# A crossbar transpose of one gathered embedding block, issued from the sync queue into a new SBUF tile

A Trainium2 kernel in raw Bass, reviewed for correctness before it was run.

## The reference

~~~python
import numpy as np
import jax
import jax.numpy as jnp
def _softmax(x, axis=-1):
    return jax.nn.softmax(x, axis=axis)
def _gelu(x):
    return jax.nn.gelu(x, approximate=True)
def _silu(x):
    return jax.nn.silu(x)
def _sigmoid(x):
    return jax.nn.sigmoid(x)
def _layernorm(x, axis=-1, eps=1e-05):
    m = jnp.mean(x, axis=axis, keepdims=True)
    v = jnp.var(x, axis=axis, keepdims=True)
    return (x - m) / jnp.sqrt(v + eps)
def _scatter_add(tgt, idx, src, axis=0):
    return tgt.at[idx].add(src)
def _segment_sum(src, seg, n):
    return jax.ops.segment_sum(src, seg, n)
kernel_name = 'mk_dlrm_tower_d1_rec_r8_2b36f3'
def setup_inputs(seed: int=0):
    np.random.seed(seed)
    _w = jnp.asarray
    def _rec_inputs():
        import jax
        import jax.numpy as jnp
        _tk = jax.random.key(seed)
        dense_ctx = jax.random.normal(jax.random.fold_in(_tk, 190), (2048, 16), jnp.float32)
        ids = jnp.stack([jax.random.randint(jax.random.fold_in(_tk, 200 + f), (2048,), 0, v, jnp.int32) for f, v in enumerate([1250, 12500, 1000, 12500, 1250, 1250, 12500, 12500, 1000, 12500, 1250, 12500, 1250, 12500, 1000, 1000])], axis=1)
        tbl_0 = 0.05 * jax.random.normal(jax.random.fold_in(_tk, 500 + 0), (1250, 256), jnp.float32)
        tbl_1 = 0.05 * jax.random.normal(jax.random.fold_in(_tk, 500 + 1), (12500, 256), jnp.float32)
        tbl_2 = 0.05 * jax.random.normal(jax.random.fold_in(_tk, 500 + 2), (1000, 256), jnp.float32)
        tbl_3 = 0.05 * jax.random.normal(jax.random.fold_in(_tk, 500 + 3), (12500, 256), jnp.float32)
        tbl_4 = 0.05 * jax.random.normal(jax.random.fold_in(_tk, 500 + 4), (1250, 256), jnp.float32)
        tbl_5 = 0.05 * jax.random.normal(jax.random.fold_in(_tk, 500 + 5), (1250, 256), jnp.float32)
        tbl_6 = 0.05 * jax.random.normal(jax.random.fold_in(_tk, 500 + 6), (12500, 256), jnp.float32)
        tbl_7 = 0.05 * jax.random.normal(jax.random.fold_in(_tk, 500 + 7), (12500, 256), jnp.float32)
        tbl_8 = 0.05 * jax.random.normal(jax.random.fold_in(_tk, 500 + 8), (1000, 256), jnp.float32)
        tbl_9 = 0.05 * jax.random.normal(jax.random.fold_in(_tk, 500 + 9), (12500, 256), jnp.float32)
        tbl_10 = 0.05 * jax.random.normal(jax.random.fold_in(_tk, 500 + 10), (1250, 256), jnp.float32)
        tbl_11 = 0.05 * jax.random.normal(jax.random.fold_in(_tk, 500 + 11), (12500, 256), jnp.float32)
        tbl_12 = 0.05 * jax.random.normal(jax.random.fold_in(_tk, 500 + 12), (1250, 256), jnp.float32)
        tbl_13 = 0.05 * jax.random.normal(jax.random.fold_in(_tk, 500 + 13), (12500, 256), jnp.float32)
        tbl_14 = 0.05 * jax.random.normal(jax.random.fold_in(_tk, 500 + 14), (1000, 256), jnp.float32)
        tbl_15 = 0.05 * jax.random.normal(jax.random.fold_in(_tk, 500 + 15), (1000, 256), jnp.float32)
        _rk = jax.random.fold_in(_tk, 7)
        W_top1 = 0.125 * jax.random.normal(jax.random.fold_in(_tk, 801), (64, 512), jnp.float32)
        W_top2 = 0.0441942 * jax.random.normal(jax.random.fold_in(_tk, 802), (512, 256), jnp.float32)
        W_top3 = 0.0625 * jax.random.normal(jax.random.fold_in(_tk, 803), (256, 1), jnp.float32)
        b_top1 = jnp.zeros((512,), jnp.float32)
        b_top2 = jnp.zeros((256,), jnp.float32)
        return (dense_ctx, ids, tbl_0, tbl_1, tbl_2, tbl_3, tbl_4, tbl_5, tbl_6, tbl_7, tbl_8, tbl_9, tbl_10, tbl_11, tbl_12, tbl_13, tbl_14, tbl_15, W_top1, b_top1, W_top2, b_top2, W_top3)
    dense_ctx, ids, tbl_0, tbl_1, tbl_2, tbl_3, tbl_4, tbl_5, tbl_6, tbl_7, tbl_8, tbl_9, tbl_10, tbl_11, tbl_12, tbl_13, tbl_14, tbl_15, W_top1, b_top1, W_top2, b_top2, W_top3 = _rec_inputs()
    def _L0_rec_setup():
        import jax, jax.numpy as jnp
        import numpy as np
        B, F, E = (512, 16, 256)
        N_LAYERS = 3
        key = jax.random.key(seed)
        k1, k2, k3 = jax.random.split(key, 3)
        x = jax.random.normal(k1, (B, F, E), dtype=jnp.float32)
        Ws = jax.random.normal(k2, (N_LAYERS, F, F * F), dtype=jnp.float32) * 0.05
        bs = jax.random.normal(k3, (N_LAYERS, F), dtype=jnp.float32) * 0.05
        return {'x': x, 'Ws': Ws, 'bs': bs}
    _L0_rec_all = _L0_rec_setup()
    _L0_rec_in = {k: v for k, v in _L0_rec_all.items() if k in ('Ws', 'bs')}
    del _L0_rec_all
    return {'dense_ctx': dense_ctx, 'ids': ids, 'tbl_0': tbl_0, 'tbl_1': tbl_1, 'tbl_2': tbl_2, 'tbl_3': tbl_3, 'tbl_4': tbl_4, 'tbl_5': tbl_5, 'tbl_6': tbl_6, 'tbl_7': tbl_7, 'tbl_8': tbl_8, 'tbl_9': tbl_9, 'tbl_10': tbl_10, 'tbl_11': tbl_11, 'tbl_12': tbl_12, 'tbl_13': tbl_13, 'tbl_14': tbl_14, 'tbl_15': tbl_15, 'W_top1': W_top1, 'b_top1': b_top1, 'W_top2': W_top2, 'b_top2': b_top2, 'W_top3': W_top3, 'L0_rec_Ws': _L0_rec_in['Ws'], 'L0_rec_bs': _L0_rec_in['bs']}
def reference(dense_ctx, ids, tbl_0, tbl_1, tbl_2, tbl_3, tbl_4, tbl_5, tbl_6, tbl_7, tbl_8, tbl_9, tbl_10, tbl_11, tbl_12, tbl_13, tbl_14, tbl_15, W_top1, b_top1, W_top2, b_top2, W_top3, L0_rec_Ws, L0_rec_bs):
    import jax
    import jax.numpy as jnp
    def _L0_rec_ref(x, Ws, bs):
        import jax, jax.numpy as jnp
        import numpy as np
        B, F, E = (512, 16, 256)
        N_LAYERS = 3
        B_, F_, E_ = x.shape
        n_layers = Ws.shape[0]
        xk = x
        outs = []
        for i in range(n_layers):
            z = jnp.einsum('bfe,bge->bfge', x, xk).reshape(B_, F_ * F_, E_)
            z = jnp.swapaxes(z, 1, 2)
            z = jnp.einsum('bcl,oc->bol', z, Ws[i]) + bs[i][None, :, None]
            z = jax.nn.relu(z)
            z = jnp.sum(z, axis=-1)
            outs.append(z)
            xk = jnp.broadcast_to(z[:, :, None], (B_, F_, E_))
        return jnp.concatenate(outs, axis=1)
    e = jnp.stack([tbl_0[ids[:, 0]], tbl_1[ids[:, 1]], tbl_2[ids[:, 2]], tbl_3[ids[:, 3]], tbl_4[ids[:, 4]], tbl_5[ids[:, 5]], tbl_6[ids[:, 6]], tbl_7[ids[:, 7]], tbl_8[ids[:, 8]], tbl_9[ids[:, 9]], tbl_10[ids[:, 10]], tbl_11[ids[:, 11]], tbl_12[ids[:, 12]], tbl_13[ids[:, 13]], tbl_14[ids[:, 14]], tbl_15[ids[:, 15]]], axis=1)
    z = _L0_rec_ref(e, L0_rec_Ws, L0_rec_bs)
    z = z.reshape(z.shape[0], -1)
    h = jnp.concatenate([z, dense_ctx], axis=1)
    h = jnp.maximum(h @ W_top1 + b_top1, 0.0)
    h = jnp.maximum(h @ W_top2 + b_top2, 0.0)
    y = h @ W_top3
    return y
_drawn_inputs = setup_inputs
def setup_inputs(seed=0):
    import zlib
    import numpy as np
    out = dict(_drawn_inputs(seed))
    spreads = {'b_top1': (0.0, 2.0), 'b_top2': (0.0, 2.0)}
    factors = {'dense_ctx': 8.0}
    for name, (base, spread) in spreads.items():
        noise = np.random.default_rng([zlib.crc32(name.encode()), seed]).standard_normal(out[name].shape)
        drawn = base * np.exp(spread * noise) if base else spread * noise
        out[name] = jnp.asarray(drawn.astype(out[name].dtype))
    for name, factor in factors.items():
        out[name] = (out[name] * factor).astype(out[name].dtype)
    return out
~~~

## The kernel before

This version passed the check below.

Parts that the change does not touch are left out, as marked.

~~~python
from contextlib import ExitStack
import numpy as np
import concourse.bass as bass
from concourse import mybir
FP32 = mybir.dt.float32
BF16 = mybir.dt.bfloat16
INT32 = mybir.dt.int32
UINT32 = mybir.dt.uint32
ALU = mybir.AluOpType
ACT = mybir.ActivationFunctionType
AX = mybir.AxisListType
VOCABS = [1250, 12500, 1000, 12500, 1250, 1250, 12500, 12500, 1000, 12500, 1250, 12500, 1250, 12500, 1000, 1000]
P = 128
BATCH = 2048
F = 16
E = 256
EC = E // P
ROWS = P // F
TILES = BATCH // ROWS
PAIR = 2
STEPS = TILES // PAIR
GROUPS = BATCH // P
PER = STEPS // GROUPS
TILES_G = PAIR * PER
BLOCKS = PAIR * EC * ROWS
WRAP = F + F // 2
SHIFTS = F // 2
PAIRS = SHIFTS * F + F // 2
SUM_COLS = PAIR * PAIRS
POOL_BLOCKS = 2
VECTOR_BLOCKS = BLOCKS - POOL_BLOCKS
J = 4
R = P // J
G4 = F // 4
DENSE = 16
HID1, HID2 = 512, 256
H1, H2 = HID1 // P, HID2 // P
EMB_RING = 8
EMB_T_RING = 16
PRODS_RING = 3
PT_RING = 2
LEAD = 4
HALF_G = 2
TURNS = G4 // HALF_G
PROJ, Z0_FIN, TURN_P, Z0_DIAG, Z0_SUM = 11, 9, 12, 9, 10
Z_BUILD = (11, 16)
ROUNDS = (12, 16)
FOLD = (14, 19)
REDUCE = (16, 20)
RELU_ADD = 19
Z_T, HIDDEN1, HIDDEN2, OUTPUT = 21, 23, (25, 28), 31
LAST, PREV = GROUPS - 1, GROUPS - 2
ROUND_AT = {PER * g + ROUNDS[k] + q: (k, g, q) for g in range(GROUPS) for k in range(2) for q in range(TURNS)
            if PER * g + ROUNDS[k] + q < STEPS}
END_ROUNDS = [(0, LAST, 0), (1, PREV, 0), (0, LAST, 1), (1, PREV, 1), (1, LAST, 0), (1, LAST, 1)]
ROUND_NO = {of: n for n, of in enumerate([ROUND_AT[s] for s in sorted(ROUND_AT)] + END_ROUNDS)}
SIDE_ORDER = sorted([(PER * g + at, what, g) for g in range(GROUPS) for what, at in
                     (("z0", Z0_SUM), ("z_t", Z_T), ("h2a", HIDDEN2[0]), ("h2b", HIDDEN2[1]), ("y", OUTPUT))])
SIDE_AT = {s: (what, g) for s, what, g in SIDE_ORDER}
CAT = 3 * F + DENSE
PROJ_BANK, FOLD_BANK, H1_BANK = 0, (0, 1), 2
def group_at(slot, offset):
    g, rest = divmod(slot - offset, PER)
    return g if rest == 0 and 0 <= g < GROUPS else None
def at_least(eng, sem, value):
    if value > 0:
        eng.wait_ge(sem, value)
def build(nc, tables, ids_t, id_limits, ident, w_cols, biases, bias_rows, bias_parts, w_proj, own_field, row_mask,
          sample_mask, fold_sel, dense_b, w_top1, b_cols1, w_top2, b_cols2, w_top3, y_out):
    ctx = ExitStack()
    with ctx:
        def sb(name, shape, dt=FP32):
            return ctx.enter_context(nc.sbuf_tensor(name, shape, dt))
        def ps(name, shape):
            return ctx.enter_context(nc.psum_tensor(name, shape, FP32))
        def sem(name):
            return ctx.enter_context(nc.semaphore(name))
        emb = sb("emb", [P, EMB_RING, PAIR * E])
        emb_t = sb("emb_t", [P, EMB_T_RING, BLOCKS * WRAP])
        prods = sb("prods", [P, PRODS_RING, BLOCKS * PAIRS])
        relu0 = sb("relu0", [P, 2, PAIR, PAIRS - F])
        pair_sum = sb("pair_sum", [P, 2, TILES_G])
        own0 = sb("own0", [P, 2, TILES_G, F])
        own_sum = sb("own_sum", [P, TILES_G])
        z0_rows = sb("z0_rows", [P, 2, TILES_G])
        z0_diag = sb("z0_diag", [P, P])
        z_cat = sb("z_cat", [P, GROUPS, CAT])
        z_wide = sb("z_wide", [P, 2, G4, R * 4])
        proj_b = sb("proj_b", [P, PT_RING, F * 2 * F])
        relu_k = sb("relu_k", [P, 2, TURNS, J, HALF_G, F * F])
        ids_sb = sb("ids_sb", [P, TILES], INT32)
        rows_sb = sb("rows_sb", [P, TILES], INT32)
        id_lim = sb("id_lim", [P, 2], INT32)
        id_lim_f = sb("id_lim_f", [P, 2])
        ident_sb = sb("ident_sb", [P, P])
        w_sb = sb("w_sb", [P, EC, 2, 2 * F])
        wp_sb = sb("wp_sb", [P, EC, 2 * F])
        bias_sb = sb("bias_sb", [P, 1])
        bias_in = sb("bias_in", [P, 2 * F])
        parts_sb = sb("parts_sb", [P, 3])
        bias_hi = sb("bias_hi", [P, 2 * F], BF16)
        bias_mid = sb("bias_mid", [P, 2 * F], BF16)
        bias_lo = sb("bias_lo", [P, 2 * F], BF16)
        rest_hi = sb("rest_hi", [P, 2 * F])
        rest_mid = sb("rest_mid", [P, 2 * F])
        bias_part = sb("bias_part", [P, 2, 2 * F])
        bias_wide = sb("bias_wide", [P, 2, F * F], BF16)
        ones_sb = sb("ones_sb", [P, P], BF16)
        own_sb = sb("own_sb", [P, F])
        row_sb = sb("row_sb", [P, ROWS])
        sample_sb = sb("sample_sb", [P, R])
        fold_sb = sb("fold_sb", [P, R])
        h0 = sb("h0", [P, 2, P])
        w1_sb = sb("w1_sb", [2 * CAT, HID1])
        w2_sb = sb("w2_sb", [P, H1, HID2])
        w3_sb = sb("w3_sb", [P, H2])
        b_cols = sb("b_cols", [P, H1 + H2])
        h1 = sb("h1", [P, 2, HID1])
        h2 = sb("h2", [P, 2, HID2])
        y_sb = sb("y_sb", [1, BATCH])
        turn_ps = ps("turn_ps", [P, 2, PAIR * E])
        sum_ps = ps("sum_ps", [P, 2, 512])
        outer_ps = ps("outer_ps", [P, J, 512])
        SIDE = slice(SUM_COLS + F, SUM_COLS + F + P)
        ids_in = sem("ids_in")
        consts_in = sem("consts_in")
        bias_in_done = sem("bias_in_done")
        later_in = sem("later_in")
        top_in = sem("top_in")
        setup = sem("setup")
        rows_ready = sem("rows_ready")
        ones_ready = sem("ones_ready")
        bias_ready = sem("bias_ready")
        gathered = [sem(f"gathered{j}") for j in range(EMB_RING)]
        turned = sem("turned")
        emb_t_ready = sem("emb_t_ready")
        prods_dve = sem("prods_dve")
        prods_other = [sem(f"prods_other{j}") for j in range(PRODS_RING)]
        sums_done = sem("sums_done")
        relu0_ready = sem("relu0_ready")
        own_sum_ready = sem("own_sum_ready")
        z0_ready = sem("z0_ready")
        diag_ready = sem("diag_ready")
        z0_done = sem("z0_done")
        z0_taken = sem("z0_taken")
        proj_done = sem("proj_done")
        proj_ready = sem("proj_ready")
        z_wide_ready = [sem(f"z_wide_ready{k}") for k in range(2)]
        outer_done = sem("outer_done")
        outer_relu = sem("outer_relu")
        fold_done = [sem(f"fold_done{k}") for k in range(2)]
        z_ready = [sem(f"z_ready{k}") for k in range(2)]
        z_t_done = sem("z_t_done")
        h0_ready = sem("h0_ready")
        h1_done = sem("h1_done")
        h1_ready = sem("h1_ready")
        h2_done = sem("h2_done")
        h2_ready = sem("h2_ready")
        y_done = sem("y_done")
        y_ready = sem("y_ready")
        y_stored = sem("y_stored")
        end_relu_act = sem("end_relu_act")
        end_relu_dve = sem("end_relu_dve")
        h1_ready_dve = sem("h1_ready_dve")
        N_CONSTS, N_BIAS, N_LATER, N_TOP = 3, 2, 5, 6
        N_OTHER = 3
        def wait_side(eng, slot):
            earlier = [(kind, n) for at, kind, n in SIDE_ORDER if at <= slot and (slot - at) % 2 == 0]
            if earlier:
                kind, n = earlier[-1]
                done, count = {"z0": (z0_taken, n + 1), "z_t": (h0_ready, n + 1), "h2a": (h2_ready, H2 * n + 1),
                               "h2b": (h2_ready, H2 * n + 2), "y": (y_ready, n + 1)}[kind]
                eng.wait_ge(done, count)
        def emb_blocks(k):
            return emb_t[:, k % EMB_T_RING, :].rearrange("p (n w) -> p n w", w=WRAP)
        def prod_blocks(k):
            return prods[:, k % PRODS_RING, :].rearrange("p (n k) -> p n k", k=PAIRS)
        def multiply(eng, k, b0, b1, own, done):
            x = emb_blocks(k)[:, b0:b1, :]
            step = [list(d) for d in x.ap]
            shifted = bass.AP(x.tensor, x.offset + 1, [step[0], step[1], [1, SHIFTS - 1], [1, F]])
            every = own.rearrange("p n (u f) -> p n u f", u=1).broadcast_to([P, b1 - b0, SHIFTS - 1, F])
            out = prod_blocks(k)[:, b0:b1, F:SHIFTS * F].rearrange("p n (s f) -> p n s f", f=F)
            eng.tensor_tensor(out, every, shifted, ALU.mult).then_inc(done, 1)
        block = ctx.enter_context(nc.Block())
        @block.sync
        def _(sp):
            sp.dma_start(ids_sb[:], ids_t).then_inc(ids_in, 16)
            sp.dma_start(id_lim[:], id_limits).then_inc(ids_in, 16)
            sp.dma_start(ident_sb[:], ident).then_inc(consts_in, 16)
            sp.dma_start(w_sb[:], w_cols).then_inc(consts_in, 16)
            sp.dma_start(bias_sb[:], biases).then_inc(consts_in, 16)
            sp.dma_start(bias_in[:], bias_rows).then_inc(bias_in_done, 16)
            sp.dma_start(parts_sb[:], bias_parts).then_inc(bias_in_done, 16)
            sp.dma_start(wp_sb[:], w_proj).then_inc(later_in, 16)
            sp.dma_start(own_sb[:], own_field).then_inc(later_in, 16)
            sp.dma_start(row_sb[:], row_mask).then_inc(later_in, 16)
            sp.dma_start(sample_sb[:], sample_mask).then_inc(later_in, 16)
            sp.dma_start(fold_sb[:], fold_sel).then_inc(later_in, 16)
            sp.wait_ge(gathered[2], PAIR * 16)
            sp.dma_start(z_cat[:, :, 3 * F:], dense_b).then_inc(top_in, 16)
            sp.dma_start(w1_sb[:], w_top1).then_inc(top_in, 16)
            sp.dma_start(w2_sb[:], w_top2).then_inc(top_in, 16)
            sp.dma_start(w3_sb[:], w_top3).then_inc(top_in, 16)
            sp.dma_start(b_cols[:, 0:H1], b_cols1).then_inc(top_in, 16)
            sp.dma_start(b_cols[:, H1:], b_cols2).then_inc(top_in, 16)
            sp.wait_ge(y_ready, GROUPS - 1)
            sp.dma_start(y_out, y_sb[:]).then_inc(y_stored, 16)
            sp.wait_ge(y_stored, 16)
        @block.gpsimd
        def _(pool):
            nc.gpsimd.memset(ones_sb[:], 1.0).then_inc(ones_ready, 1)
            pool.wait_ge(rows_ready, 1)
            def gather(k, t):
                if k < STEPS:
                    if t == 0:
                        at_least(pool, turned, k - EMB_RING + 1)
                    rows = rows_sb[:, PAIR * k + t:PAIR * k + t + 1].bitcast(UINT32)
                    nc.gpsimd.indirect_dma_start(
                        out=emb[:, k % EMB_RING, t * E:(t + 1) * E], out_offset=None, in_=tables,
                        in_offset=bass.IndirectOffsetOnAxis(ap=rows, axis=0)).then_inc(gathered[k % EMB_RING], 16)
            def half_shift(k):
                if k < STEPS:
                    pool.wait_ge(emb_t_ready, 2 * (k + 1))
                    at_least(pool, sums_done, k - PRODS_RING + 1)
                    x = emb_blocks(k)
                    nc.gpsimd.tensor_tensor(prod_blocks(k)[:, :, SHIFTS * F:], x[:, :, 0:SHIFTS], x[:, :, SHIFTS:F],
                                            ALU.mult).then_inc(prods_other[k % PRODS_RING], 1)
            def last_blocks(k):
                if k < STEPS:
                    multiply(nc.gpsimd, k, VECTOR_BLOCKS, BLOCKS, emb_blocks(k)[:, VECTOR_BLOCKS:, 0:F],
                             prods_other[k % PRODS_RING])
            def z0_spread(g):
                pool.wait_ge(z0_ready, g + 1)
                at_least(pool, z0_done, g)
                z = z0_rows[:, g % 2, :].rearrange("p (q j u) -> p j q u", j=J, u=1).broadcast_to([P, J, G4, ROWS])
                m = row_sb[:].rearrange("p (a b r) -> p a b r", a=1, b=1).broadcast_to([P, J, G4, ROWS])
                nc.gpsimd.tensor_tensor(z0_diag[:].rearrange("p (j q r) -> p j q r", j=J, q=G4), z, m,
                                        ALU.mult).then_inc(diag_ready, 1)
            def z_spread(k, g):
                pool.wait_ge(z0_taken if k == 0 else z_ready[0], g + 1)
                if g > 0:
                    pool.wait_ge(outer_done, ROUND_NO[k, g - 1, TURNS - 1] + 1)
                z = z_cat[:, g, k * F:(k + 1) * F].rearrange("p (q u a) -> p q u a", q=G4, u=1)
                m = sample_sb[:].rearrange("p (q r a) -> p q r a", q=1, a=1)
                nc.gpsimd.tensor_tensor(z_wide[:, k, :, :].rearrange("p q (r a) -> p q r a", a=4),
                                        z.broadcast_to([P, G4, R, 4]), m.broadcast_to([P, G4, R, 4]),
                                        ALU.mult).then_inc(z_wide_ready[k], 1)
            for k in range(LEAD):
                for t in range(PAIR):
                    gather(k, t)
            pool.wait_ge(later_in, N_LATER * 16)
            for slot in range(-1, STEPS):
                gather(slot + 1 + LEAD, 0)
                half_shift(slot + 1)
                gather(slot + 1 + LEAD, 1)
                last_blocks(slot + 1)
                if (g := group_at(slot, Z0_DIAG)) is not None:
                    z0_spread(g)
                for k in range(2):
                    if (g := group_at(slot, Z_BUILD[k])) is not None:
                        z_spread(k, g)
            z_spread(1, PREV)
        @block.vector
        def _(dve):
            dve.wait_ge(ids_in, 2 * 16)
            nc.vector.tensor_copy(id_lim_f[:], id_lim[:]).then_inc(setup, 1)
            dve.wait_ge(setup, 1)
            nc.vector.tensor_scalar(rows_sb[:], ids_sb[:], 0.0, id_lim_f[:, 0:1], ALU.max, ALU.min).then_inc(setup, 1)
            dve.wait_ge(setup, 2)
            nc.vector.tensor_scalar(rows_sb[:], rows_sb[:], id_lim_f[:, 1:2], None, ALU.add).then_inc(rows_ready, 1)
            dve.wait_ge(bias_in_done, N_BIAS * 16)
            nc.vector.tensor_copy(bias_hi[:], bias_in[:]).then_inc(setup, 1)
            dve.wait_ge(setup, 3)
            nc.vector.tensor_tensor(rest_hi[:], bias_in[:], bias_hi[:], ALU.subtract).then_inc(setup, 1)
            dve.wait_ge(setup, 4)
            nc.vector.tensor_copy(bias_mid[:], rest_hi[:]).then_inc(setup, 1)
            dve.wait_ge(setup, 5)
            nc.vector.tensor_tensor(rest_mid[:], rest_hi[:], bias_mid[:], ALU.subtract).then_inc(setup, 1)
            dve.wait_ge(setup, 6)
            nc.vector.tensor_copy(bias_lo[:], rest_mid[:]).then_inc(setup, 1)
            dve.wait_ge(setup, 7)
            nc.vector.tensor_scalar(bias_part[:, 0, :], bias_hi[:], parts_sb[:, 0:1], None, ALU.mult).then_inc(setup, 1)
            dve.wait_ge(setup, 8)
            nc.vector.scalar_tensor_tensor(out=bias_part[:, 1, :], in0=bias_mid[:], scalar=parts_sb[:, 1:2],
                                           in1=bias_part[:, 0, :], op0=ALU.mult, op1=ALU.add).then_inc(setup, 1)
            dve.wait_ge(setup, 9)
            nc.vector.scalar_tensor_tensor(out=rest_mid[:], in0=bias_lo[:], scalar=parts_sb[:, 2:3],
                                           in1=bias_part[:, 1, :], op0=ALU.mult, op1=ALU.add).then_inc(setup, 1)
            dve.wait_ge(setup, 10)
            b = rest_mid[:].rearrange("p (k u o) -> p k u o", k=2, u=1).broadcast_to([P, 2, F, F])
            nc.vector.tensor_copy(bias_wide[:].rearrange("p k (f o) -> p k f o", o=F), b).then_inc(bias_ready, 1)
            def products(k):
                if k < STEPS:
                    dve.wait_ge(emb_t_ready, 2 * (k + 1))
                    at_least(dve, sums_done, k - PRODS_RING + 1)
                    own = turn_ps[:, k % 2, :].rearrange("p (n f) -> p n f", f=F)[:, 0:VECTOR_BLOCKS, :]
                    multiply(nc.vector, k, 0, VECTOR_BLOCKS, own, prods_dve)
            def finish0(g):
                dve.wait_ge(relu0_ready, 3 * PER * (g + 1))
                nc.vector.tensor_reduce(own_sum[:], own0[:, g % 2, :, :], AX.X, ALU.add).then_inc(own_sum_ready, 1)
                dve.wait_ge(own_sum_ready, g + 1)
                at_least(dve, diag_ready, g - 1)
                nc.vector.scalar_tensor_tensor(out=z0_rows[:, g % 2, :], in0=pair_sum[:, g % 2, :], scalar=2.0,
                                               in1=own_sum[:], op0=ALU.mult, op1=ALU.add).then_inc(z0_ready, 1)
            def turn_proj(g):
                dve.wait_ge(proj_done, g + 1)
                if g >= PT_RING:
                    dve.wait_ge(outer_done, ROUND_NO[1, g - PT_RING, TURNS - 1] + 1)
                nc.vector.transpose(proj_b[:, g % PT_RING, :].rearrange("p (f m) -> p f m", f=F),
                                    outer_ps[:, PROJ_BANK, :].rearrange("p (s f) -> p f s", f=F)).then_inc(proj_ready, 1)
            def relu_add(g):
                n = ROUND_NO[1, g, 1]
                dve.wait_ge(outer_done, n + 1)
                dve.wait_ge(outer_relu, n)
                at_least(dve, fold_done[1], g)
                first, second = (relu_k[:, 1, q, :, :, :].rearrange("p j h n -> p (j h n)") for q in range(TURNS))
                nc.vector.scalar_tensor_tensor(out=second, in0=outer_ps[:].rearrange("p j n -> p (j n)"), scalar=0.0,
                                               in1=first, op0=ALU.max, op1=ALU.add).then_inc(outer_relu, 1)
            def reduce_fields(k, g):
                dve.wait_ge(fold_done[k], g + 1)
                nc.vector.tensor_reduce(z_cat[:, g, (k + 1) * F:(k + 2) * F],
                                        outer_ps[:, FOLD_BANK[k], 0:F * F].rearrange("p (f o) -> p o f", o=F),
                                        AX.X, ALU.add).then_inc(z_ready[k], 1)
            def z0_spread_last():
                dve.wait_ge(z0_ready, GROUPS)
                dve.wait_ge(z0_done, LAST)
                z = z0_rows[:, LAST % 2, :].rearrange("p (q j u) -> p j q u", j=J, u=1).broadcast_to([P, J, G4, ROWS])
                m = row_sb[:].rearrange("p (a b r) -> p a b r", a=1, b=1).broadcast_to([P, J, G4, ROWS])
                nc.vector.tensor_tensor(z0_diag[:].rearrange("p (j q r) -> p j q r", j=J, q=G4), z, m,
                                        ALU.mult).then_inc(diag_ready, 1)
            def z_spread_last(k, z):
                m = sample_sb[:].rearrange("p (q r a) -> p q r a", q=1, a=1)
                nc.vector.tensor_tensor(z_wide[:, k, :, :].rearrange("p q (r a) -> p q r a", a=4),
                                        z.rearrange("p (q u a) -> p q u a", q=G4, u=1).broadcast_to([P, G4, R, 4]),
                                        m.broadcast_to([P, G4, R, 4]), ALU.mult).then_inc(z_wide_ready[k], 1)
            def relu_half(k, g, q, src):
                dve.wait_ge(outer_done, ROUND_NO[k, g, q] + 1)
                dve.wait_ge(fold_done[k], g)
                nc.vector.tensor_scalar(relu_k[:, k, q, 2:, :, :].rearrange("p j h n -> p j (h n)"), src, 0.0, None,
                                        ALU.max).then_inc(end_relu_dve, 1)
            def relu_hidden1_odd(g, bank):
                dve.wait_ge(h1_done, g + 1)
                dve.wait_ge(h2_done, H2 * (g - 1))
                for i in (1, 3):
                    nc.vector.tensor_scalar(h1[:, g % 2, i * P:(i + 1) * P], bank[:, i // 2 * P:(i // 2 + 1) * P], b_cols[:, i:i + 1], 0.0,
                                            ALU.add, ALU.max).then_inc(h1_ready_dve, 1)
            def reduce_last(k, g, src):
                dve.wait_ge(fold_done[k], g + 1)
                nc.vector.tensor_reduce(z_cat[:, g, (k + 1) * F:(k + 2) * F], src.rearrange("p (f o) -> p o f", o=F),
                                        AX.X, ALU.add).then_inc(z_ready[k], 1)
            for slot in range(STEPS):
                products(slot)
                if (g := group_at(slot, RELU_ADD)) is not None:
                    relu_add(g)
                if (g := group_at(slot, Z0_FIN)) is not None:
                    finish0(g)
                if (g := group_at(slot, TURN_P)) is not None:
                    turn_proj(g)
                for k in range(2):
                    if (g := group_at(slot, REDUCE[k])) is not None:
                        reduce_fields(k, g)
            turn_proj(LAST)
            finish0(LAST)
            z0_spread_last()
            reduce_last(0, PREV, outer_ps[:, 1, 0:F * F])
            dve.wait_ge(z0_done, GROUPS)
            z_spread_last(0, sum_ps[:, 1, SUM_COLS:SUM_COLS + F])
            relu_half(0, LAST, 0, outer_ps[:, 2:, :])
            relu_half(1, PREV, 0, sum_ps[:])
            relu_half(0, LAST, 1, outer_ps[:, 2:, :])
            relu_half(1, PREV, 1, sum_ps[:])
            reduce_last(0, LAST, outer_ps[:, 0, 0:F * F])
            dve.wait_ge(z_ready[0], GROUPS)
            dve.wait_ge(outer_done, ROUND_NO[1, PREV, 1] + 1)
            z_spread_last(1, z_cat[:, LAST, F:2 * F])
            reduce_last(1, PREV, turn_ps[:, 0, 0:F * F])
            relu_half(1, LAST, 0, outer_ps[:, 2:, :])
            relu_half(1, LAST, 1, sum_ps[:])
            reduce_last(1, LAST, outer_ps[:, 0, 0:F * F])
            relu_hidden1_odd(PREV, outer_ps[:, 3, :])
            dve.wait_ge(z_t_done, GROUPS)
            dve.wait_ge(h1_done, LAST - 1)
            nc.vector.tensor_copy(h0[:, LAST % 2, :], sum_ps[:, 0, 0:P]).then_inc(h0_ready, 1)
            relu_hidden1_odd(LAST, sum_ps[:, 1, :])
        @block.scalar
        def _(act):
            act.wait_ge(consts_in, N_CONSTS * 16)
            nc.scalar.activation(h1[:, 0, 0:1], bias_sb[:], ACT.Relu)
            def take_turned(k):
                if k < STEPS:
                    act.wait_ge(turned, k + 1)
                    old = k - EMB_T_RING
                    at_least(act, sums_done, old + 1)
                    at_least(act, proj_done, old // PER + 1)
                    src = turn_ps[:, k % 2, :].rearrange("p (n f) -> p n f", f=F)
                    out = emb_blocks(k)
                    nc.scalar.copy(out[:, :, 0:F], src).then_inc(emb_t_ready, 1)
                    nc.scalar.copy(out[:, :, F:WRAP], src[:, :, 0:F // 2]).then_inc(emb_t_ready, 1)
            def squares(k):
                if k < STEPS:
                    act.wait_ge(emb_t_ready, 2 * (k + 1))
                    at_least(act, sums_done, k - PRODS_RING + 1)
                    nc.scalar.square(prod_blocks(k)[:, :, 0:F], emb_blocks(k)[:, :, 0:F]).then_inc(prods_other[k % PRODS_RING], 1)
            def relu_pairs(k):
                if k < STEPS:
                    g, i = divmod(k, PER)
                    act.wait_ge(sums_done, k + 1)
                    if i == 0:
                        at_least(act, z0_ready, g - 1)
                    for t in range(PAIR):
                        nc.scalar.activation(relu0[:, k % 2, t, :], sum_ps[:, k % 2, t * PAIRS + F:(t + 1) * PAIRS], ACT.Relu, bias=bias_sb[:, 0:1],
                                             accum_out=pair_sum[:, g % 2, PAIR * i + t:PAIR * i + t + 1]).then_inc(relu0_ready, 1)
                    own = sum_ps[:, k % 2, 0:SUM_COLS].rearrange("p (t k) -> p t k", k=PAIRS)[:, :, 0:F]
                    nc.scalar.activation(own0[:, g % 2, PAIR * i:PAIR * (i + 1), :], own, ACT.Relu,
                                         bias=bias_sb[:, 0:1]).then_inc(relu0_ready, 1)
            def relu_round(k, g, q):
# ... lines 418 to 496 left out
        def _(pe):
            pe.wait_ge(consts_in, N_CONSTS * 16)
            def wait_gathered(k):
                if k < STEPS:
                    pe.wait_ge(gathered[k % EMB_RING], PAIR * 16 * (k // EMB_RING + 1))
            def wait_sums_read(slot):
                at_least(pe, relu0_ready, 3 * min(slot - 1, STEPS - (slot - STEPS) % 2))
            def turn(k):
                if k < STEPS:
                    if k < 2:
                        wait_gathered(k)
                    at_least(pe, prods_dve, k - 1)
                    for i in range(PAIR * EC):
                        if i == 2 and k - 4 in SIDE_AT:
                            wait_side(pe, k - 4)
                        if i == 3:
                            wait_sums_read(k - 2)
                        last = nc.tensor.transpose(turn_ps[:, k % 2, i * P:(i + 1) * P], emb[:, k % EMB_RING, i * P:(i + 1) * P],
                                                   ident_sb[:])
                    last.then_inc(turned, 1)
            def sum_pairs(k):
                if k < STEPS:
# ... lines 519 to 522 left out
                    pe.wait_ge(prods_other[k % PRODS_RING], N_OTHER * (k // PRODS_RING + 1))
                    x = prods[:, k % PRODS_RING, :].rearrange("p (t c r k) -> p c r t k", t=PAIR, c=EC, r=ROWS)
                    for c in range(EC):
                        for odd in range(2):
# ... lines 527 to 594 left out
            def project(g):
                pe.wait_ge(emb_t_ready, 2 * PER * (g + 1))
                x = emb_t[:, g % 2 * PER:(g % 2 + 1) * PER, :].rearrange("p (q a) (t c r w) -> p a t c q r w",
                                                                         a=2, t=PAIR, c=EC, r=ROWS)
                for c in range(EC):
                    for j in range(J):
# ... lines 601 to 711 left out
def shape_constants():
# ... lines 713 to 715 left out
    return dict(
        id_limits=np.tile(np.stack([np.array(VOCABS) - 1, np.cumsum([0] + VOCABS[:-1])], axis=1).astype(np.int32), (ROWS, 1)),
# ... lines 718 to 723 left out
def kernel(**inputs):
# ... lines 725 to 734 left out
    arrays = {
        "tables": np.concatenate([x[f"tbl_{i}"] for i in range(F)], axis=0),
        "ids_t": ids, "id_limits": const["id_limits"], "ident": const["ident"],
        "w_cols": w_cols, "biases": np.tile(b[0].reshape(F, 1), (ROWS, 1)),
        "bias_rows": np.tile(b[1:3].reshape(1, 2 * F), (P, 1)), "bias_parts": const["bias_parts"],
# ... lines 740 to 748 left out
    args = [nc.dram_tensor(name, a.shape, mybir.dt.from_np(a.dtype), kind="ExternalInput").ap() for name, a in arrays.items()]
    y = nc.dram_tensor("y", (1, BATCH), FP32, kind="ExternalOutput").ap()
# ... lines 751 to 754 left out
~~~

## The change

The change adds a DMA-crossbar path beside the TensorE transposes. Once step 2's embedding rows have landed in the ring, the sync engine views one fp32 half of that slot as 2-byte elements. It transposes that [128, 512] view into a new tile `xt` of four 128-column blocks. The transfer has its own semaphore, and the sync engine waits for it before going on to the final store; the rest of the pipeline is untouched.

~~~diff
--- before.py
+++ after.py
@@ -106,8 +106,9 @@
         bias_part = sb("bias_part", [P, 2, 2 * F])
         bias_wide = sb("bias_wide", [P, 2, F * F], BF16)
         ones_sb = sb("ones_sb", [P, P], BF16)
         own_sb = sb("own_sb", [P, F])
+        xt = sb("xt", [P, 4, P], BF16)
         row_sb = sb("row_sb", [P, ROWS])
         sample_sb = sb("sample_sb", [P, R])
         fold_sb = sb("fold_sb", [P, R])
         h0 = sb("h0", [P, 2, P])
@@ -158,8 +159,9 @@
         h2_ready = sem("h2_ready")
         y_done = sem("y_done")
         y_ready = sem("y_ready")
         y_stored = sem("y_stored")
+        xt_in = sem("xt_in")
         end_relu_act = sem("end_relu_act")
         end_relu_dve = sem("end_relu_dve")
         h1_ready_dve = sem("h1_ready_dve")
         N_CONSTS, N_BIAS, N_LATER, N_TOP = 3, 2, 5, 6
@@ -203,8 +205,11 @@
             sp.dma_start(w2_sb[:], w_top2).then_inc(top_in, 16)
             sp.dma_start(w3_sb[:], w_top3).then_inc(top_in, 16)
             sp.dma_start(b_cols[:, 0:H1], b_cols1).then_inc(top_in, 16)
             sp.dma_start(b_cols[:, H1:], b_cols2).then_inc(top_in, 16)
+            sp.wait_ge(gathered[2], PAIR * 16)
+            sp.dma_start_transpose(xt[:], emb[:, 2, 0:E].bitcast(BF16)).then_inc(xt_in, 16)
+            sp.wait_ge(xt_in, 16)
             sp.wait_ge(y_ready, GROUPS - 1)
             sp.dma_start(y_out, y_sb[:]).then_inc(y_stored, 16)
             sp.wait_ge(y_stored, 16)
         @block.gpsimd
~~~

## The check

The check is the build for the chip, then a run in the instruction-level simulator with its race detector on. The run must end, and the outputs must be finite and agree with the reference within bounds. The ways it can end:

A. it passes
B. a data race: two accesses to the same memory (SBUF, PSUM or DRAM) that nothing orders, a PSUM bank conflict among them
C. a semaphore race: a wait that different increments can meet, or an increment or clear that is not ordered with a wait and can change what the wait sees
D. deadlock or hang: instructions wait on each other for ever, whether the build finds the cycle, the simulator stops, or the run times out
E. NaN or inf turns up in an output or on the way
F. wrong values: finite, but they differ from the reference by more than the check allows
G. a read of memory that was never written or still holds another tile's data, or an access out of bounds
H. the build refuses the kernel: no space, an operand or instruction that the hardware rules do not allow, or a check of the builder such as low-precision accumulation
I. the chip stops the program with an error

## The review, before the run

The change touches one new tile (`xt`), one new semaphore (`xt_in`), one existing semaphore (`gathered[2]`) and one existing ring buffer (`emb`, slot 2).

**1. `emb` slot 2: the new reader against the next writer. This deserves the least trust.**
- The new DMA reads `emb[:, 2, 0:E]`, which is the t=0 half of ring slot 2.
- Slot 2 is written by `gather(k, t)` for every k with `k % EMB_RING == 2`: k = 2, 10, 18, …, 122. That is sixteen fills, and the t=0 half is rewritten fifteen times after the first.
- Read after write is covered. `sp.wait_ge(gathered[2], PAIR * 16)` waits for 32, which both gathers of k=2 must complete.
- Write after read is guarded only by `at_least(pool, turned, k - EMB_RING + 1)`. For k=10 this is `turned >= 3`.
- `turned` is incremented only by PE, after its transposes of that slot. It records that PE has finished reading step 2 and says nothing about the sync queue's DMA.
- `xt_in` is waited on only by SP (`sp.wait_ge(xt_in, 16)`). No Pool wait depends on it, directly or through another engine.
- SP's earlier loads signal `ids_in`, `consts_in`, `bias_in_done`, `later_in` and `top_in`. All of those DMAs are issued before the transpose, so none can carry its completion.
- Pool issues gather 10 at slot 5, since `slot + 1 + LEAD` = 10, and may do so while the transpose is still unissued or in flight.
- In simulated time the transpose probably finishes first, because SP issues it soon after the top-weight loads. That is timing and not ordering. A detector that follows semaphores finds an unordered read and write of the same bytes.
- The t=1 gather writes `E:2E` and does not overlap.

**2. `gathered[2]` as a semaphore.** SP already waited for the same value before the `z_cat` load. Gather 10's increments come only after `turned >= 3`, which itself needs PE to have seen 32. Only the k=2 pair can reach 32, so the repeated wait is unambiguous.

**3. `xt` and `xt_in`.** One DMA writes `xt` and nothing reads it. One increment of 16 meets one wait of 16. Safe.

**4. Deadlock.** SP's added waits are met by the first fill and by its own DMA. The later `y_ready` wait and the final store are unchanged. No other engine's `wait_ge` depends on what SP does after this point.

**5. Space.** `xt` takes 4 × 128 × 2 = 1 KiB per partition. The listed tiles total about 195,000 bytes before it, against roughly 208 KiB usable. Fits.

**6. Transpose rules.** The Trainium skill's "DMA: Bandwidth & Descriptors" asks for an SP or ACT queue, 2-byte elements, an SBUF destination, a partition dimension that is a multiple of 16 and 32-byte alignment.
- The source view is [128, 512] bf16 and the destination holds 128 × 4 × 128 elements.
- The byte sizes of the tiles allocated before `xt` sum to 173,152, a multiple of 32.
- This is the only transposing stream, since the Pool gathers are plain indirect DMAs.
- Builder acceptance of an SBUF source with a three-dimensional output remains a smaller doubt.

**7. Numerics.** Splitting fp32 words into bf16 halves does not give the transpose of the fp32 values as whole words. Low mantissa halves can look like NaN or inf: about 1 in 256, or roughly 128 among 32,768 words. These never reach `y_out`. They matter only if the simulator checks a DMA's bf16 data for finiteness.

**8. Output.** The `y` path neither reads `xt` nor sees different `emb` data, because the transpose only reads the ring. Wrong values are unlikely.

The missing edge is a Pool wait on `xt_in` before gather 10, t=0.

Chances: A 9%, B 61%, C 2%, D 2%, E 8%, F 1%, G 2%, H 14%, I 1%.

Forecast: B

## The result

The version produced NaN or inf.

~~~text
NonfiniteError: emb has 124 nan elements, 0.189208984375%
~~~

## The repair

A later version passed the same check. Against the failing version:

~~~diff
--- before.py
+++ after.py
@@ -101,19 +101,19 @@
         bias_hi = sb("bias_hi", [P, 2 * F], BF16)
         bias_mid = sb("bias_mid", [P, 2 * F], BF16)
         bias_lo = sb("bias_lo", [P, 2 * F], BF16)
         rest_hi = sb("rest_hi", [P, 2 * F])
         rest_mid = sb("rest_mid", [P, 2 * F])
         bias_part = sb("bias_part", [P, 2, 2 * F])
         bias_wide = sb("bias_wide", [P, 2, F * F], BF16)
         ones_sb = sb("ones_sb", [P, P], BF16)
         own_sb = sb("own_sb", [P, F])
-        xt = sb("xt", [P, 4, P], BF16)
+        xt = sb("xt", [P, 2, P], mybir.dt.uint16)
         row_sb = sb("row_sb", [P, ROWS])
         sample_sb = sb("sample_sb", [P, R])
         fold_sb = sb("fold_sb", [P, R])
         h0 = sb("h0", [P, 2, P])
         w1_sb = sb("w1_sb", [2 * CAT, HID1])
         w2_sb = sb("w2_sb", [P, H1, HID2])
         w3_sb = sb("w3_sb", [P, H2])
         b_cols = sb("b_cols", [P, H1 + H2])
         h1 = sb("h1", [P, 2, HID1])
@@ -201,19 +201,20 @@
             sp.dma_start(fold_sb[:], fold_sel).then_inc(later_in, 16)
             sp.wait_ge(gathered[2], PAIR * 16)
             sp.dma_start(z_cat[:, :, 3 * F:], dense_b).then_inc(top_in, 16)
             sp.dma_start(w1_sb[:], w_top1).then_inc(top_in, 16)
             sp.dma_start(w2_sb[:], w_top2).then_inc(top_in, 16)
             sp.dma_start(w3_sb[:], w_top3).then_inc(top_in, 16)
             sp.dma_start(b_cols[:, 0:H1], b_cols1).then_inc(top_in, 16)
             sp.dma_start(b_cols[:, H1:], b_cols2).then_inc(top_in, 16)
             sp.wait_ge(gathered[2], PAIR * 16)
-            sp.dma_start_transpose(xt[:], emb[:, 2, 0:E].bitcast(BF16)).then_inc(xt_in, 16)
+            sp.wait_ge(consts_in, N_CONSTS * 16)
+            sp.dma_start_transpose(xt[:], ident_sb[:].bitcast(mybir.dt.uint16)).then_inc(xt_in, 16)
             sp.wait_ge(xt_in, 16)
             sp.wait_ge(y_ready, GROUPS - 1)
             sp.dma_start(y_out, y_sb[:]).then_inc(y_stored, 16)
             sp.wait_ge(y_stored, 16)
         @block.gpsimd
         def _(pool):
             nc.gpsimd.memset(ones_sb[:], 1.0).then_inc(ones_ready, 1)
             pool.wait_ge(rows_ready, 1)
             def gather(k, t):
~~~

## Which parts matter

Each of these was run through the same check:

- only the part of the repair at lines 110 to 110 (from `xt = sb("xt", [P, 4, P], BF16)`) of the failing version: was refused by the build ("AssertionError: assertion failed: out_dtype == in_dtype /   line 756, in kernel: build(nc, *args, y) /   line 188, in build: @block.sync")
- only the part of the repair at lines 210 to 210 (from `sp.dma_start_transpose(xt[:], emb[:, 2, 0:E].bitcast(BF16)).then_inc(x`) of the failing version: was refused by the build ("AssertionError: assertion failed: out_dtype == in_dtype /   line 757, in kernel: build(nc, *args, y) /   line 188, in build: @block.sync")

## Why

The fault is in one line: `sp.dma_start_transpose(xt[:], emb[:, 2, 0:E].bitcast(BF16)).then_inc(xt_in, 16)`. `emb` holds fp32 embedding words. The bitcast presents each word as two bf16 values, and the lower one is the low 16 bits of an fp32 mantissa. Those bits are not a number of their own.

A bf16 value is NaN or inf when its eight exponent bits are all ones. For nearly random mantissa bits that happens once in 256. `emb[:, 2, 0:E]` has 128 × 256 = 32,768 words, so about 128 low halves should be non-finite. About one of those has a zero mantissa and reads as inf, which leaves about 127 NaN. The upper halves carry the sign, exponent and top mantissa of ordinary table values and are finite.

The message agrees: "emb has 124 nan elements, 0.189208984375%". 124 / 0.00189208984375 is 65,536, which is 128 × 512, the size of the bf16 view. The tensor named is `emb`, the source of the transpose.

Missing data is an unlikely source. `sp.wait_ge(gathered[2], PAIR * 16)` waits for both gathers of that slot. The earlier version, which gathers the same rows but has no such view, passed.

The repair changes two things that bear on this:
- The element type becomes `mybir.dt.uint16` on both sides. Integers have no NaN pattern.
- The source becomes `ident_sb`. Its words are 0.0 and 1.0, whose halves are 0x0000 and 0x3F80, finite even as bf16.

By this arithmetic either change alone, with `xt` matched to it, would remove the NaN. Neither was tried that way. The two partial runs each left the types unequal and were refused with "assertion failed: out_dtype == in_dtype". They show that the tile's type and the view's type must change together. They do not separate the type from the source.

The smallest change suggested for the NaN is uint16 on both sides with `emb` kept and `xt` at [P, 4, P]; not run. It would leave the read of `emb` slot 2 unordered with gather 10, which needs its own wait.

The shape [P, 2, P] follows from the new source: 128 fp32 columns are 256 halves. The added `sp.wait_ge(consts_in, N_CONSTS * 16)` orders the transpose after the load of `ident_sb`. Neither removes the NaN.

The uint16 view states correctly that raw bits are moved, so it is more than silencing. The change of source, however, gives up the crossbar transpose of the embedding rows. No line shown reads `xt`, so the output does not depend on either.

The new source also removes the read of `emb` slot 2, which no line shown orders before gather 10 rewrites its first half. Whether the race detector would have reported that is not settled: the only message is the non-finite one.

## On a chip

Probably only the checker objects to the NaN: the Trainium skill's "DMA: Bandwidth & Descriptors" describes the crossbar transpose as reordering data on the write side and names no fault on bit patterns, and no line shown reads `xt`. The unordered read of `emb` could put later rows, whole or in part, into that unread tile; nothing shown tests this on a chip. The same page's dtype row for the transpose names bf16 and fp16; the repair's uint16 transpose passed the build and the simulator, and no chip run of it is shown.

## The review in hindsight

The review found the mechanism and then chose another letter. Item 7 says that "Low mantissa halves can look like NaN or inf: about 1 in 256, or roughly 128 among 32,768 words." The run counted 124 NaN. The review gave E 8% and B 61%.

The step that went wrong is the weight given after "These never reach `y_out`. They matter only if the simulator checks a DMA's bf16 data for finiteness." Nothing shown contradicts either sentence, but the review left that condition open and weighed it as unlikely. The check's wording for this case covers a NaN "in an output or on the way", so reaching `y_out` was not required.

The code already made the NaNs nearly certain. `.bitcast(BF16)` is applied to fp32 table values drawn at random, and the DMA is told that its elements are floats.

The missing order between the transpose and gather 10 is argued from quoted lines, and nothing shown refutes it. No run confirms it either. The tool reported the non-finite source, and the repaired version no longer reads `emb` there.

## What to carry to other kernels

When fp32 words are viewed as 2-byte elements only to be moved, check what the halves are as numbers. Low halves of nearly random fp32 mantissas, read as bf16, are NaN or inf about once in 256, and a checker that inspects operands can stop the run even if no output depends on them. An unsigned 16-bit type has no such patterns, but for this transpose it must be set on the source view and the destination tile together, because the builder asserts that the two types are equal; check too that the target's transpose path takes that type. A failure message's count and percentage give the number of elements checked, which helps to identify the view.
